# A change to a kernel

A Trainium2 kernel in raw Bass. Each change is traced through the code before it is run; then its result is given, and at the end why.

## The kernel

This version passes the check below. Parts that the changes do not touch are left out, as marked.

~~~python
from contextlib import ExitStack
import concourse.bass as bass
from concourse import mybir
F32 = mybir.dt.float32
F32R = mybir.dt.float32r
I32 = mybir.dt.int32
BF16 = mybir.dt.bfloat16
ALU = mybir.AluOpType
ACT = mybir.ActivationFunctionType
AX = mybir.AxisListType
P = 128
B, S, D = 32, 128, 256
H, DH = 16, 16
DK = D // P
PAIRS = B // 2
# ... lines 16 to 24 left out
UT = TOK
FH = FT // 2
SHARED = B * S // UT
BEFORE = 8
FULL = 2 * B * S // UT - 1
HALF = E + 1
TILES = FULL + HALF
UNITS = SHARED + TILES
ROWS = FULL * UT + HALF * P
ROW = D + 2
SLOTS = ROWS // P
PICKS = 2 * B
CHUNK = 16
PIECE = 4
LATE_SUMS = 9
SENT_BEHIND = 4
SECOND_FROM = 2
KINDS = ("w_gate", "w_up", "w_down")
# ... lines 43 to 49 stand in the diff
        ("qx", 3), ("o1_1", 2), ("to1_0", 2), ("sx", 3), ("tm_0", 4), ("s3_1", 4), ("to1_1", 2), ("turn_h2", 6),
        ("turn_px", 3), ("v3", 4), ("pvx", 3), ("logits", 6), ("s3t_0", 4), ("qk1_0", 0), ("tm_1", 4), ("out1", 2),
        ("s3t_1", 4), ("qk1_1", 0), ("s1_0", 1), ("s1_1", 1), ("pv3_0", 4), ("out3", 5), ("turn_lg", 6),
        ("turn_h", 3), ("pv3_1", 4), ("v1", 0),],
    "act": [
        ("o1hi_1", 3), ("h2e", 7), ("pxe", 4), ("o3_hi", 6), ("v3e", 5), ("ctx_hi", 3), ("lgc", 7), ("exp3_00", 5),
        ("exp3_01", 5), ("exp3_02", 5), ("exp3_03", 5), ("exp3_10", 5), ("exp3_11", 5), ("sq_h", 4), ("exp3_12", 5),
        ("exp3_13", 5), ("norm_h", 4), ("exp1_0", 2), ("h_hi", 4), ("pvc_0", 5), ("exp1_1", 2), ("pvc_1", 5),
        ("t1e_0", 2), ("x1_hi", 3), ("q3_0e", 4), ("t1e_1", 2), ("q3_1e", 4), ("k3_0e", 4), ("k3_1e", 4),
        ("x_hi", 0), ("sq_h2", 6), ("qxe", 3), ("norm_h2", 6), ("o1hi_0", 2), ("expx", 3),],
    "dve": [
        ("max3_0", 5), ("o1e_1", 3), ("o1lo_0", 3), ("maxx", 4), ("qs_0", 5), ("max3_1", 5), ("recx", 4),
        ("o1lo_1", 3), ("z2", 4), ("bn2", 4), ("qs_1", 5), ("qk1_0e", 1), ("y1", 3), ("bn1", 3), ("qk1_1e", 1),
        ("o3_lo", 6), ("max1_0", 2), ("sub1_0", 2), ("max1_1", 2), ("sub1_1", 2), ("x3", 6), ("lge", 7),
        ("den1_0", 2), ("h_lo", 4), ("e3_0", 5), ("r3_0", 5), ("v1e", 1), ("e3_1", 5), ("x1_lo", 3), ("r3_1", 5),
        ("den1_1", 2), ("o1e_0", 2), ("voe", 3),],
    "pool": [
        ("norm_x2", 5), ("root1", 4), ("root_h", 5), ("norm_x1", 4), ("x_lo", 1), ("root_h2", 7), ("o3e_0", 6),
# ... lines 68 to 101 left out
def bank_users():
    last, found = {}, {}
    for it in range(PAIRS + MAX_LAG):
        for job, lag in SCHEDULE["pe"]:
            if 0 <= it - lag < PAIRS:
                found[job, it - lag] = sorted({last[b] for b in BANK[job] if b in last})
                last.update((b, (job, it - lag)) for b in BANK[job])
    return found
def in_order(engine):
    return [(job, it - lag) for it in range(PAIRS + MAX_LAG) for job, lag in SCHEDULE[engine] if 0 <= it - lag < PAIRS]
# ... lines 112 to 116 left out
def phase_a(nc, t, scratch, sem, kept):
    ctx = ExitStack()
    def sb(name, shape, dt=F32):
        return ctx.enter_context(nc.sbuf_tensor(name, shape, dt))
    with ctx:
# ... lines 122 to 177 left out
        x2_x3, h2_in = (kept["late"][:, 2 * D * i:2 * D * (i + 1)].rearrange("p (b d) -> p b d", b=2) for i in range(2))
        h2_t = kept["late"][:, 4 * D:6 * D].rearrange("p (d n) -> p d n", d=DK)
        stats = {n: sb(f"stats_{n}", [P, 2, 6]) for n in ("y1", "z2")}
        mean_var = {n: sb(f"mean_var_{n}", [P, 2, 2]) for n in ("y1", "z2")}
        var_eps = {n: sb(f"var_eps_{n}", [P, 2]) for n in ("y1", "z2", "h", "h2")}
        rstd = {n: sb(f"rstd_{n}", [P, 2]) for n in ("y1", "z2", "h", "h2")}
# ... lines 184 to 190 left out
        factor = {n: p3t[:, i // 2, 4 * (i % 2):4 * (i % 2) + 4, :].rearrange("p h n -> p (h n)").rearrange("p (d n) -> p d n", d=DK)
                  for i, n in enumerate(("xq", "xk", "xv", "xo"))}
# ... lines 193 to 196 left out
        counters = {family: sem(f"{family[0]}_done") for family in sorted(set(FAMILY.values())) if family[0] not in RINGS}
        done = {job: counters[FAMILY[job]] for job in JOBS if job not in RINGS}
        loaded = {job: [sem(f"{job}_{i}") for i in range(BUFS[b])] for job, b in RINGS.items()}
        const_loaded, factor_loaded = sem("const_loaded"), sem("factor_loaded")
        first_loaded, second_loaded, rest_loaded = sem("first_loaded"), sem("second_loaded"), sem("rest_loaded")
        raw_hi_done, raw_lo_done = sem("raw_hi_done"), sem("raw_lo_done")
        factors_ready, product_hi_done, product_done = (sem(n) for n in ("factors_ready", "product_hi_done", "product_done"))
        zeros_set = sem("zeros_set")
        eps_done, half_step_done = sem("eps_done"), sem("half_step_done")
# ... lines 206 to 228 left out
        with nc.Block() as block:
            @block.sync
            def _(sp):
# ... lines 232 to 241 left out
                def step(job, pair):
# ... lines 243 to 256 left out
                    elif job == "store_q1":
                        after(sp, "qk1_0e", pair)
                        after(sp, "qk1_1e", pair)
                        for i, n in enumerate(("q1", "k1")):
# ... lines 261 to 293 left out
                def load_kept():
                    for last in ("qk1_0", "qk1_1", "v1"):
                        after(sp, last, PAIRS - 1)
                    for k, n in enumerate(KINDS):
# ... lines 298 to 301 left out
                for it in range(PAIRS + MAX_LAG):
                    if it == PAIRS + 3:
                        load_kept()
                    for job, lag in SCHEDULE["sp"]:
                        if 0 <= it - lag < PAIRS:
# ... lines 307 to 500 left out
            def _(act):
# ... lines 502 to 506 left out
                def split_products():
                    act.wait_ge(factors_ready, 1)
                    for i, (n, scale) in enumerate((("wqx", D ** -0.5), ("wvo", 1.0))):
# ... lines 510 to 515 left out
                def step(job, pair):
# ... lines 517 to 572 left out
                    elif job in ("norm_h", "norm_h2"):
# ... lines 574 to 576 left out
                        for a in range(2):
                            ins = act.activation(dst[:, a, :], src[:, a, :], ACT.Copy, scale=rstd[name][:, a:a + 1])
# ... lines 579 to 663 left out
            def _(dve):
                def low(i):
                    n = split_order[i]
                    dve.wait_ge(raw_hi_done, i + 1)
                    dve.scalar_tensor_tensor(out=w_lo[n][:, :, :], in0=raw[n], scalar=scales.get(n, 1.0),
                                             in1=w_hi[n][:, :, :].bitcast(F32), op0=ALU.mult, op1=ALU.subtract).then_inc(raw_lo_done, 1)
                def low_products():
# ... lines 671 to 673 left out
                    for i, (n, scale) in enumerate((("wqx", D ** -0.5), ("wvo", 1.0))):
                        dve.wait_ge(product_hi_done, i + 1)
                        dve.scalar_tensor_tensor(out=w_lo[n][:, :, :], in0=psum[:, 512 * i:512 * (i + 1)].rearrange("p (d n) -> p d n", d=DK),
                                                 scalar=scale, in1=w_hi[n][:, :, :].bitcast(F32), op0=ALU.mult, op1=ALU.subtract)\
# ... lines 678 to 691 left out
                def moments(job, name, src, ready, user, pair):
                    after(dve, ready, pair)
                    free(dve, user, pair)
                    for a in range(2):
                        ins = dve.bn_stats(stats[name][:, a, :], src[:, a, :])
                    half_step(ins)
                    for a in range(2):
                        ins = dve.bn_aggr(mean_var[name][:, a, :], stats[name][:, a, :])
                    ins.then_inc(done[job], 1)
                def step(job, pair):
# ... lines 702 to 729 left out
                    elif job in ("o1e_0", "o1e_1"):
# ... lines 731 to 734 left out
                        dve.tensor_tensor(p1[:, a, :].rearrange("p (c d) -> p c d", d=DH),
                                          bank[f"o1_{a}"].rearrange("p (c d) -> p c d", d=DH),
                                          rden1[:, a, :].unsqueeze(2).to_broadcast([P, 32, DH]), ALU.mult).then_inc(done[job], 1)
# ... lines 738 to 767 left out
                    elif job == "z2":
                        after(dve, "pvx", pair)
                        after(dve, "recx", pair)
                        for a in range(2):
                            rows = x1[:, pair % BUFS["x1"], a, :]
                            ins = dve.scalar_tensor_tensor(out=rows, in0=bank["pvx"][:, a * D:(a + 1) * D],
                                                           scalar=rden_x[:, a:a + 1], in1=rows,
                                                           op0=ALU.mult, op1=ALU.add)
# ... lines 776 to 778 left out
                    elif job == "h_lo":
                        after(dve, "h_hi", pair)
                        for dk in range(DK):
                            ins = dve.scalar_tensor_tensor(out=parts["h"][1][:, dk, :], in0=bank["turn_h"][:, dk * TOK:(dk + 1) * TOK],
                                                           scalar=norm1[:, dk:dk + 1], in1=parts["h"][0][:, dk, :].bitcast(F32),
                                                           op0=ALU.mult, op1=ALU.subtract)
# ... lines 785 to 798 left out
                    elif job in ("qs_0", "qs_1"):
# ... lines 800 to 803 left out
                        for half in range(2):
                            ins = dve.scalar_tensor_tensor(out=qs[:, a, half:NG:2, :],
                                                           in0=bank[f"tm_{a}"][:, 0:DK * S].rearrange("p (c n) -> p c n", c=DK),
                                                           scalar=head_mask[:, 1 - half:2 - half],
                                                           in1=q3[:, half:NG:2, a * S:(a + 1) * S], op0=ALU.mult, op1=ALU.add)
                        ins.then_inc(done[job], 1)
                    elif job in ("e3_0", "e3_1"):
                        a = int(job[3])
                        after(dve, f"pvc_{a}", pair)
                        dve.scalar_tensor_tensor(out=rden3[:, a, :], in0=bank[f"pv3_{a}"][:, DK * S:2 * DK * S],
                                                 scalar=head_mask[:, 0:1], in1=rden3[:, a, :], op0=ALU.mult, op1=ALU.add)\
# ... lines 815 to 845 left out
            def _(pool):
                roots = [0]
                def root(job, name, src, scale, eps, ready, user, pair):
# ... lines 849 to 851 left out
                    pool.tensor_scalar(var_eps[name][:, :], src, scale, eps, ALU.mult, ALU.add).then_inc(eps_done, 1)
                    pool.wait_ge(eps_done, roots[0])
                    pool.tensor_tensor(rstd[name][:, :], var_eps[name][:, :], half_power[:, :], ALU.pow).then_inc(done[job], 1)
                def normalize(job, name, src, dst, ready, pair):
                    after(pool, ready, pair)
                    for a in range(2):
                        ins = pool.tensor_scalar(dst[:, a, :], src[:, a, :], mean_var[name][:, a, 0:1], rstd[name][:, a:a + 1],
                                                 ALU.subtract, ALU.mult)
                    ins.then_inc(done[job], 1)
                def step(job, pair):
# ... lines 862 to 875 left out
                    elif job == "root1":
                        root(job, "y1", mean_var["y1"][:, :, 1], 1.0, 1e-5, "bn1", "norm_x1", pair)
                    elif job == "root2":
                        root(job, "z2", mean_var["z2"][:, :, 1], 1.0, 1e-5, "bn2", "norm_x2", pair)
# ... lines 880 to 883 left out
                    elif job == "norm_x1":
                        free(pool, "turn_x1", pair, BUFS["x1"])
                        free(pool, "norm_x2", pair, BUFS["x1"])
                        normalize(job, "y1", x_res[:, pair % BUFS["x_res"], :, :], x1[:, pair % BUFS["x1"], :, :], "root1", pair)
                    elif job == "norm_x2":
                        for user in ("x3", "sum", "norm_h"):
                            free(pool, user, pair, BUFS["x2"])
                        normalize(job, "z2", x1[:, pair % BUFS["x1"], :, :], x2[:, pair % BUFS["x2"], :, :], "root2", pair)
                    elif job in ("o3e_0", "o3e_1"):
# ... lines 893 to 899 left out
                        pool.tensor_tensor(rows, rows, rden3[:, a, :].rearrange("p (g n) -> p g n", g=DK), ALU.mult).then_inc(done[job], 1)
# ... lines 901 to 911 left out
    def all_stored(engine):
        for job in ("store_sum", "store_h2", "store_h2t"):
            after(engine, job, PAIRS - 1)
# ... lines 915 to 919 left out
def phase_b(nc, t, scratch, sem, kept, all_stored, out):
    ctx = ExitStack()
    def sb(name, shape, dt=F32):
        return ctx.enter_context(nc.sbuf_tensor(name, shape, dt))
    with ctx:
        WC = DK * DFF
# ... lines 926 to 932 left out
        acc = sb("acc", [P, B, D])
# ... lines 934 to 949 left out
        y_rows = kept["late"][:, :].rearrange("p (i j d) -> p i j d", i=3, j=2)
# ... lines 951 to 969 left out
        late = spent[:, WC + 4 * ROW:3 * WC]
        more_than = late[:, 0:E * SHARED].rearrange("p (e j) -> p e j", e=E)
        past = late[:, E * SHARED:E * SHARED + TILES * E].rearrange("p (i e) -> p i e", e=E)
# ... lines 973 to 990 left out
        which = sb("which", [P, SLOTS, 2])
# ... lines 992 to 995 left out
        stats = sb("stats_b", [P, B, 6])
        mean_var = sb("mean_var_b", [P, B, 2])
        var_eps = sb("var_eps_b", [P, B])
        rstd = sb("rstd_b", [P, B])
        half_power = sb("half_power_b", [P, B])
        neg_mean = sb("neg_mean", [P, B])
        shift = sb("shift", [P, B])
        gate = [ctx.enter_context(nc.psum_tensor(f"gate{i}", [P, FH * UT], F32)) for i in range(2)]
        up = [ctx.enter_context(nc.psum_tensor(f"up{i}", [P, FH * UT], F32)) for i in range(2)]
        down = [ctx.enter_context(nc.psum_tensor(f"down{i}", [P, 2 * D], F32)) for i in range(2)]
        turned = [ctx.enter_context(nc.psum_tensor(f"turned{i}", [P, DK * UT], F32)) for i in range(2)]
        loaded = sem("b_loaded")
        tokens_loaded = kept["tokens_loaded"]
        weighed, weights_stored = sem("weighed"), sem("weights_stored")
        hits_done, lefts_done, hits_by_row, hits_by_pick = (sem(n) for n in ("hits_done", "lefts_done", "hits_by_row", "hits_by_pick"))
        inverted, inverse_done = sem("inverted"), sem("inverse_done")
        raw_loaded = [sem(f"w_loaded{i}") for i in range(3)]
        rows_loaded = [sem(f"rows_loaded{i}") for i in range(2)]
        w_hi_done, w_lo_done = sem("w_hi_done"), sem("w_lo_done")
        turned_done, tok_hi_done, tok_lo_done = sem("turned_b"), sem("tok_hi_done"), sem("tok_lo_done")
        gate_up_ready, silu_done, prod_done = sem("gate_up_ready"), sem("silu_done"), sem("prod_done")
        act_hi_done, act_lo_done = sem("act_hi_done"), sem("act_lo_done")
        down_ready, down_read = sem("down_ready"), sem("down_read")
        sent = [sem(f"sent{i}") for i in range(3)]
        sums_added = sem("sums_added")
        route, route_max, route_exp, ratio_ready, ratio_exp = (
            sem(n) for n in ("route", "route_max", "route_exp", "ratio_ready", "ratio_exp"))
        chosen_done, ranked, rank_read, table_done = (
            sem(n) for n in ("chosen_done", "ranked", "rank_read", "table_done"))
        ones_b_set, pool_set = sem("ones_b_set"), sem("pool_set")
# ... lines 1026 to 1031 stand in the diff
        KEPT = 16 * len(KINDS)
        def raw_of(use):
            return [kept["weights"][:, k, :] for k in range(3)] if use == 0 else raws[(use - 1) % 3]
        FIRST_TILE, AFTER_TILES = BEFORE, BEFORE + TILES
        ORDER = [*range(FULL - 3 * HALF), *(x for h in range(HALF) for x in (*range(FULL - 3 * (HALF - h), FULL - 3 * (HALF - h) + 3), FULL + h))]
        def tile_of(n):
            return n - FIRST_TILE if FIRST_TILE <= n < AFTER_TILES else None
        def pair_of(n):
            return n if n < FIRST_TILE else n - TILES
        def weights_of(n):
            i = tile_of(n)
            return (ws_hi, ws_lo) if i is None else (we_hi[:, i % 2], we_lo[i % 2])
        def split_count(n, kind):
            i = tile_of(n)
            return kind + 1 if i is None else 3 + 3 * i + kind + 1
        def gate_at(k):
            return 2 * k + 1
        def up_at(k):
            return 2 * k + 2
        first_results, second_results = (scratch["results"][i * P * B:(i + 1) * P * B, :].rearrange("(p b) d -> p b d", p=P) for i in range(2))
        def parts_of(n):
            i = tile_of(n)
            return 2 if i is None or ORDER[i] < FULL else 1
        def is_half(n):
# ... lines 1056 to 1061 stand in the diff
            return 16 * sum(parts_of(FIRST_TILE + k) for k in range(i % 3, i, 3))
        def rows_upto(i):
            return 16 * sum(parts_of(FIRST_TILE + k) for k in range(i % 2, i + 1, 2))
        def block_of(i):
            return min(ORDER[i], FULL) * UT // P + max(ORDER[i] - FULL, 0)
        def turned_upto(n):
            return tile_of(n) + 1
        def used(b, n):
            return b[:, 0:FH * P * parts_of(n)]
        def low_products(k):
            n = k // 2
            if is_half(n):
                return half_lo_done, halves_upto(n)
            return act_lo_done, k + 1 - 2 * halves_upto(n)
        def product_read(k):
            n = k // 2
            return (act_turned, halves_upto(n)) if is_half(n) else low_products(k)
        with nc.Block() as block:
            @block.sync
            def _(sp):
# ... lines 1082 to 1088 left out
                def load_expert(i):
                    e = sp.value_load(expert_table[0:1, ORDER[i]:ORDER[i] + 1], min_val=1, max_val=E)
                    for k, n in enumerate(KINDS):
# ... lines 1092 to 1095 left out
                sp.dma_start(scratch["h2"][:, :, D:ROW], choice_weights[:, :, :]).then_inc(weights_stored, 16)
                load_unit(3, 3)
                sp.wait_ge(table_done, 1)
                load_expert(0)
                for u in range(4, BEFORE):
                    load_unit(u, u)
                sp.wait_ge(inverse_done, 1)
                load_expert(1)
                load_expert(2)
                for u in range(BEFORE, BEFORE + 2):
                    load_unit(u, u)
                for i in range(2, TILES):
                    if i == LATE_SUMS:
                        sp.dma_start(acc[:, 2 * BEFORE:B, :], scratch["sum"][:, 2 * BEFORE:B, :]).then_inc(loaded, 16)
                    if i + 1 < TILES:
                        sp.wait_ge(w_lo_done, split_count(FIRST_TILE + i - 2, 2))
                        load_expert(i + 1)
# ... lines 1113 to 1119 stand in the diff
            def _(pe):
                def turn(n):
                    i = tile_of(n)
                    if i is None:
                        return
                    pe.wait_ge(rows_loaded[i % 2], rows_upto(i))
                    src = slot_rows[:, i % 2, :, :]
                    if n >= 2:
                        pe.wait_ge(tok_lo_done, n - 1)
                        if is_half(n - 2):
                            pe.wait_ge(half_lo_done, halves_upto(n - 2))
                    for dk in range(DK):
                        for j in range(parts_of(n)):
                            mm = pe.transpose(turned[n % 2][:, dk * UT + j * P:dk * UT + (j + 1) * P],
                                              src[:, j, dk * P:(dk + 1) * P], ident[:, :])
                    mm.then_inc(turned_done, 1)
                def gate_up(n, h):
# ... lines 1137 to 1142 left out
                    for kind, bank in ((0, gate[h]), (1, up[h])):
# ... lines 1144 to 1146 left out
                        if is_half(n):
                            for m, (wp, hp, dk) in enumerate(terms):
# ... lines 1149 to 1151 left out
                        else:
                            for fi, (m, (wp, hp, dk)) in ((x, y) for x in range(FH) for y in enumerate(terms)):
                                f = h * FH + fi
                                mm = pe.matmul(bank[:, fi * UT:(fi + 1) * UT], wp[:, kind, dk * DFF + f * P:dk * DFF + (f + 1) * P],
                                               hp[:, n % 2, dk, :], start=(m == 0), stop=(m == 3 * DK - 1))
                        mm.then_inc(gate_up_ready, 1)
                def turn_products(n):
                    pe.wait_ge(prod_done, 2 * n + 2)
                    for f in range(FT):
                        mm = pe.transpose(turned[n % 2][:, f * P:(f + 1) * P], prod[:, f // FH, f % FH * P:(f % FH + 1) * P], ident[:, :])
                    mm.then_inc(act_turned, 1)
                def down_unit(n):
                    w_hi, w_lo = weights_of(n)
                    pe.wait_ge(w_lo_done, split_count(n, 2))
                    pe.wait_ge(*low_products(2 * n + 1))
                    if n >= 2:
                        pe.wait_ge(down_read, n - 1)
                    for j in range(parts_of(n)):
                        m = 0
# ... lines 1171 to 1178 stand in the diff
                    for q in chunks:
                        pe.wait_ge(lefts_done, q + 1)
                        pe.wait_ge(hits_by_row, q * CHUNK // B + 1)
                        pe.wait_ge(hits_by_pick, q * CHUNK // B + 1)
                        for k in range(q * CHUNK, (q + 1) * CHUNK):
                            mm = pe.matmul(table, lefts[:, k, :], spread[:, k, :], start=(k == 0), stop=(k == PICKS - 1))
                    mm.then_inc(inverted, 1)
                def count_choices():
                    pe.wait_ge(loaded, 16 * 3)
                    pe.wait_ge(ones_b_set, 1)
                    pe.wait_ge(chosen_done, 1)
                    picks = chosen[:, :, :].rearrange("p e b -> p (e b)")
                    pe.matmul(down[1][:, 0:E * B], tri[:, :], picks, start=True, stop=True)
                    pe.matmul(down[1][:, E * B:2 * E * B], ones[:, :], picks, start=True, stop=True).then_inc(ranked, 1)
                for n in range(UNITS):
                    gate_up(n, 0)
                    if n == 1:
                        count_choices()
# ... lines 1197 to 1207 left out
                    elif tokens_first(n):
                        if n > FIRST_TILE:
                            down_unit(n - 1)
                        if n + 1 < UNITS:
                            turn(n + 1)
                        gate_up(n, 1)
                    else:
                        gate_up(n, 1)
                        if n + 1 < UNITS:
# ... lines 1217 to 1222 left out
                down_unit(UNITS - 1)
            @block.scalar
            def _(act):
                def split(n, kind):
# ... lines 1227 to 1230 left out
                    if i is not None and i >= 2:
                        if kind < 2:
                            act.wait_ge(gate_up_ready, up_at(2 * n - 3))
                        else:
                            act.wait_ge(down_ready, n - 1)
                    act.activation(w_hi[:, kind, :], raw_of(use)[kind], ACT.Copy).then_inc(w_hi_done, 1)
                def token_hi(n):
# ... lines 1238 to 1246 left out
                    for dk in range(DK):
                        ins = act.activation(tok_hi[:, n % 2, dk, 0:width], turned[n % 2][:, dk * UT:dk * UT + width], ACT.Copy,
# ... lines 1249 to 1256 left out
                def product_hi(n, h):
                    k = 2 * n + h
                    act.wait_ge(prod_done, k + 1)
                    if n >= 2:
                        act.wait_ge(down_ready, n - 1)
                    act.activation(act_hi[:, n % 2, h * FH:(h + 1) * FH, :], prod[:, h, :].rearrange("p (f n) -> p f n", f=FH), ACT.Copy).then_inc(act_hi_done, 1)
                def half_hi(n):
                    act.wait_ge(act_turned, halves_upto(n))
                    act.wait_ge(down_ready, n - 1)
                    act.activation(act_hi[:, n % 2, :, 0:P], turned[n % 2][:, :].rearrange("p (f n) -> p f n", f=FT), ACT.Copy)\
                       .then_inc(act_hi_done, 2)
                def weigh_tile(n):
                    i = tile_of(n)
                    act.wait_ge(down_ready, n + 1)
                    if i == 0:
                        act.wait_ge(down_read, FIRST_TILE)
# ... lines 1273 to 1275 left out
                    for j in range(parts_of(n)):
                        ins = act.activation(y_rows[:, i % 3, j, :], down[n % 2][:, j * D:(j + 1) * D], ACT.Copy,
                                             scale=slot_weights[:, i, j:j + 1])
                    ins.then_inc(down_read, 1)
                def normalize(ranks):
                    for k in ranks:
                        pair = FINISH[k]
                        act.wait_ge(rstd_b_done, k // 2 + 1)
                        for n in range(2 * pair, 2 * pair + 2):
                            ins = act.activation(acc[:, n, :], acc[:, n, :], ACT.Identity, bias=shift[:, n:n + 1],
                                                 scale=rstd[:, n:n + 1])
                        ins.then_inc(norm_done, 1)
# ... lines 1288 to 1303 left out
                def split_next(n, kind):
                    if n + 1 < UNITS and tile_of(n + 1) is not None:
                        split(n + 1, kind)
                def tokens_next(n):
                    if n + 1 < UNITS:
                        token_hi(n + 1)
                for n in range(UNITS):
# ... lines 1311 to 1336 left out
                        product_hi(n, 0)
                        if n == AFTER_TILES:
                            weigh_tile(n - 1)
                        silu_half(n, 1)
                        split_next(n, 2)
                        product_hi(n, 1)
                        if FIRST_TILE < n < AFTER_TILES:
                            weigh_tile(n - 1)
                    else:
                        product_hi(n, 0)
                        split_next(n, 1)
                        silu_half(n, 1)
                        tokens_next(n)
                        product_hi(n, 1)
                        if n < AFTER_TILES:
                            weigh_tile(n - 1)
                        split_next(n, 2)
# ... lines 1354 to 1360 stand in the diff
                def step_of_route(instruction):
                    own[0] += 1
                    instruction.then_inc(route, 1)
                    dve.wait_ge(route, own[0])
                def wide(x):
                    return x[:, :].unsqueeze(2).to_broadcast([P, B, E])
                def best(n):
                    top = f"top{n + 1}"
                    step_of_route(dve.tensor_reduce(rows[top][:, :], pr[:, :, :], AX.X, ALU.max))
                    step_of_route(dve.tensor_tensor(eq[:, :, :], pr[:, :, :], wide(rows[top]), ALU.is_equal))
                    step_of_route(dve.scalar_tensor_tensor(out=eq[:, :, :], in0=eq[:, :, :], scalar=-float(E),
                                                           in1=expert_iota, op0=ALU.mult, op1=ALU.add))
                    step_of_route(dve.tensor_reduce(rows["at"][:, :], eq[:, :, :], AX.X, ALU.min))
                    step_of_route(dve.tensor_tensor(one_hot[n][:, :, :], eq[:, :, :], wide(rows["at"]), ALU.is_equal))
                def choose_first():
                    dve.wait_ge(loaded, 16 * 3)
                    dve.wait_ge(route_exp, 1)
                    step_of_route(dve.tensor_reduce(rows["sum"][:, :], pr[:, :, :], AX.X, ALU.add))
                    step_of_route(dve.reciprocal(rows["sum"][:, :], rows["sum"][:, :]))
                    step_of_route(dve.tensor_tensor(pr[:, :, :], pr[:, :, :], wide(rows["sum"]), ALU.mult))
                    best(0)
                def choose_second():
                    step_of_route(dve.scalar_tensor_tensor(out=pr[:, :, :], in0=one_hot[0][:, :, :], scalar=-2.0,
                                                           in1=pr[:, :, :], op0=ALU.mult, op1=ALU.add))
# ... lines 1385 to 1393 left out
                def count_tiles():
                    dve.wait_ge(ranked, 1)
                    before = down[1][:, 0:E * B]
                    total = down[1][:, E * B:2 * E * B]
                    step_of_route(dve.tensor_tensor_scan(out=upto, data0=c["restart"], data1=total, initial=0.0,
                                                         op0=ALU.mult, op1=ALU.add))
# ... lines 1400 to 1408 left out
                    def upto_of(dst, src):
                        step_of_route(dve.tensor_tensor_scan(out=f[dst], data0=c["ones"], data1=f[src], initial=0.0,
                                                             op0=ALU.mult, op1=ALU.add))
                    step_of_route(dve.tensor_reduce(f["full"], more_than[:, :, :], AX.X, ALU.add))
                    step_of_route(dve.scalar_tensor_tensor(out=f["rest"], in0=f["full"], scalar=-float(UT), in1=count,
                                                           op0=ALU.mult, op1=ALU.add))
# ... lines 1415 to 1419 left out
                    step_of_route(dve.tensor_tensor(f["grown"], f["grown"], f["large"], ALU.mult))
                    step_of_route(dve.scalar_tensor_tensor(out=f["half"], in0=f["rest"], scalar=0.0, in1=f["large"],
                                                           op0=ALU.is_gt, op1=ALU.add))
                    step_of_route(dve.scalar_tensor_tensor(out=f["half"], in0=f["grown"], scalar=-2.0, in1=f["half"],
                                                           op0=ALU.mult, op1=ALU.add))
                    step_of_route(dve.tensor_tensor(f["full"], f["full"], f["grown"], ALU.add))
                    upto_of("full_upto", "full")
                def find_slots():
                    f = {n: x[:, :] for n, x in few.items()}
                    step_of_route(dve.tensor_scalar(f["over"], f["full_upto"], float(FULL), 2.0, ALU.is_gt, ALU.mult))
                    step_of_route(dve.tensor_tensor(f["half"], f["half"], f["over"], ALU.add))
                    step_of_route(dve.tensor_tensor(few["half"][:, 1:E], few["half"][:, 1:E], few["over"][:, 0:E - 1], ALU.subtract))
                    step_of_route(dve.tensor_tensor_scan(out=f["half_upto"], data0=c["ones"], data1=f["half"], initial=0.0,
                                                         op0=ALU.mult, op1=ALU.add))
                    step_of_route(dve.tensor_scalar(f["full_rows"], f["full"], float(UT), None, ALU.mult))
                    step_of_route(dve.scalar_tensor_tensor(out=f["full_base"], in0=f["full_upto"], scalar=float(UT), in1=f["full_rows"],
                                                           op0=ALU.mult, op1=ALU.subtract))
                    step_of_route(dve.tensor_tensor(f["half_base"], f["half_upto"], f["half"], ALU.subtract))
                    step_of_route(dve.tensor_scalar(f["half_base"], f["half_base"], float(P), float(FULL * UT), ALU.mult, ALU.add))
                    step_of_route(dve.scalar_tensor_tensor(out=f["half_base"], in0=f["full_upto"], scalar=-float(UT), in1=f["half_base"],
                                                           op0=ALU.mult, op1=ALU.add))
# ... lines 1441 to 1444 left out
                    step_of_route(dve.tensor_tensor(further, further, by_token("half_base"), ALU.mult))
                    step_of_route(dve.tensor_tensor(slot[:, :, :], slot[:, :, :], by_token("full_base"), ALU.add))
                    step_of_route(dve.tensor_tensor(slot[:, :, :], slot[:, :, :], further, ALU.add))
                    for n in range(2):
                        step_of_route(dve.tensor_tensor(eq[:, :, :], one_hot[n][:, :, :],
                                                        slot[:, :, :].rearrange("p e b -> p b e"), ALU.mult))
                        step_of_route(dve.tensor_reduce(slot_of[:, n, :], eq[:, :, :], AX.X, ALU.add))
                def find_blocks():
# ... lines 1453 to 1455 left out
                    step_of_route(dve.scalar_tensor_tensor(out=slot_place[:, :, :], in0=slot_block[:, :, :], scalar=-float(P),
                                                           in1=slot_of[:, :, :], op0=ALU.mult, op1=ALU.add))
# ... lines 1458 to 1465 left out
                def read_inverse():
                    dve.wait_ge(inverted, len(INVERT))
                    table = turned[(FIRST_TILE + 1) % 2]
                    by_row, by_pick = table[:, 0:SLOTS], table[:, SLOTS:2 * SLOTS]
                    v = {n: x[:, :] for n, x in inverse.items()}
                    dve.tensor_copy(v["to"], by_pick).then_inc(route, 1)
# ... lines 1472 to 1475 left out
                    dve.scalar_tensor_tensor(out=v["token"], in0=by_row, scalar=float(B), in1=v["to"], op0=ALU.mult, op1=ALU.add)\
                       .then_inc(route, 1)
                    dve.tensor_tensor(v["dump"], v["none"], c["dump"], ALU.mult).then_inc(route, 1)
                    own[0] += 3
                    step_of_route(dve.tensor_tensor(which[:, :, 0], v["none"], v["second"], ALU.add))
                    dve.tensor_scalar(which[:, :, 0], which[:, :, 0], -1.0, 1.0, ALU.mult, ALU.add).then_inc(route, 1)
                    own[0] += 1
                    step_of_route(dve.scalar_tensor_tensor(out=v["token"], in0=v["second"], scalar=-float(B), in1=v["token"],
                                                           op0=ALU.mult, op1=ALU.add))
                    dve.tensor_scalar(source_row[:, :], v["token"], -1.0, 0.0, ALU.add, ALU.max).then_inc(inverse_done, 1)
                    step_of_route(dve.scalar_tensor_tensor(out=v["to"], in0=v["second"], scalar=float(B * S), in1=v["token"],
                                                           op0=ALU.mult, op1=ALU.add))
                    step_of_route(dve.tensor_scalar(v["to"], v["to"], -1.0, None, ALU.add))
                    dve.tensor_tensor(result_row[:, :], v["to"], v["dump"], ALU.add).then_inc(inverse_done, 1)
                def weigh_slots(i):
                    parts, at = parts_of(FIRST_TILE + i), block_of(i)
                    dve.wait_ge(rows_loaded[i % 2], rows_upto(i))
                    step_of_route(dve.tensor_tensor(weighing[:, 0:parts, :], slot_rows[:, i % 2, 0:parts, D:ROW],
                                                    which[:, at:at + parts, :], ALU.mult))
# ... lines 1495 to 1504 left out
                def weigh():
# ... lines 1506 to 1509 left out
                    dve.tensor_tensor(second, rows["ratio"][:, :], first, ALU.mult).then_inc(weighed, 1)
# ... lines 1511 to 1517 left out
                def token_lo(n):
# ... lines 1519 to 1526 left out
                    for dk in range(DK):
                        ins = dve.scalar_tensor_tensor(out=tok_lo[:, n % 2, dk, 0:width], in0=turned[n % 2][:, dk * UT:dk * UT + width],
                                                       scalar=norm2[:, dk:dk + 1], in1=tok_hi[:, n % 2, dk, 0:width].bitcast(F32),
                                                       op0=ALU.mult, op1=ALU.subtract)
                    ins.then_inc(tok_lo_done, 1)
                def product(n, h):
# ... lines 1533 to 1537 left out
                    dve.tensor_tensor(used(prod[:, h, :], n), used(silu[:, h, :], n), used(up[h][:, :], n), ALU.mult).then_inc(prod_done, 1)
                def half_lo(n):
                    dve.wait_ge(act_hi_done, 2 * n + 2)
                    dve.tensor_tensor(act_lo[:, n % 2, :, 0:P], turned[n % 2][:, :].rearrange("p (f n) -> p f n", f=FT),
# ... lines 1542 to 1546 left out
                def read_down(n):
                    dve.wait_ge(down_ready, n + 1)
                    src = down[n % 2][:, :].rearrange("p (j d) -> p j d", j=2)
                    pair = acc[:, 2 * pair_of(n):2 * pair_of(n) + 2, :]
                    if n < FIRST_TILE:
                        dve.tensor_copy(pair, src).then_inc(down_read, 1)
                    else:
                        dve.wait_ge(down_read, n)
                        dve.wait_ge(total_loaded[total_of[pair_of(n)]], 32)
                        dve.tensor_tensor(pair, src, pair, ALU.add).then_inc(down_read, 1)
                def moments(pair):
                    if pair < FIRST_TILE:
                        dve.wait_ge(total_loaded[total_of[pair]], 32)
                    else:
                        dve.wait_ge(down_read, pair + TILES + 1)
                    for n in range(2 * pair, 2 * pair + 2):
                        ins = dve.bn_stats(stats[:, n, :], acc[:, n, :])
                    step_of_route(ins)
                    for n in range(2 * pair, 2 * pair + 2):
                        ins = dve.bn_aggr(mean_var[:, n, :], stats[:, n, :])
                    ins.then_inc(var_done, 1)
                def finish(ranks):
                    for k in ranks:
                        moments(FINISH[k])
                ROUTING = {(0, 0): (choose_second,), (0, 1): (weigh, count_tiles), (1, 0): (find_slots,), (1, 1): (find_blocks, place),
                           (2, 0): (lambda: hit_blocks(0),), (2, 1): (lambda: hit_blocks(1),), (3, 0): (lambda: hit_places(0),),
                           (3, 1): (lambda: hit_places(1),), (4, 0): (lambda: hit_places(2),), (4, 1): (lambda: hit_places(3),),
                           (5, 1): (read_inverse,)}
                largest()
                token_lo(0)
                for kind in range(3):
                    split_lo(0, kind)
                choose_first()
                def split_next(n, kind):
                    if n + 1 < UNITS and tile_of(n + 1) is not None:
                        split_lo(n + 1, kind)
                def tokens_next(n):
                    if n + 1 < UNITS:
# ... lines 1585 to 1590 stand in the diff
                        tokens_next(n)
                        product_lo(n, 0)
                        for part in ROUTING.get((n, 0), ()):
                            part()
                        product(n, 1)
                        product_lo(n, 1)
                        for part in ROUTING.get((n, 1), ()):
                            part()
                    elif n == FIRST_TILE - 1:
                        split_next(n, 0)
                        product_lo(n, 0)
                        read_down(n - 2)
                        product(n, 1)
                        product_lo(n, 1)
                        split_next(n, 1)
                        read_down(n - 1)
                        tokens_next(n)
                        split_next(n, 2)
# ... lines 1609 to 1619 left out
                        split_next(n, 2)
                    elif tokens_first(n):
                        split_next(n, 0)
                        tokens_next(n)
                        split_next(n, 1)
                        product_lo(n, 0)
                        product(n, 1)
                        if n == FIRST_TILE:
                            read_down(n - 1)
                        split_next(n, 2)
                        product_lo(n, 1)
                    else:
                        split_next(n, 0)
                        product_lo(n, 0)
                        product(n, 1)
                        tokens_next(n)
                        split_next(n, 1)
# ... lines 1637 to 1649 stand in the diff
                pool.memset(half_power[:, :], -0.5).then_inc(pool_set, 1)
                pool.wait_ge(loaded, 16 * 3)
                for half in range(2):
                    pool.wait_ge(hits_done, half + 1)
                    for at in range(half * B, (half + 1) * B, PIECE):
                        picks = slice(at, at + PIECE)
                        ins = pool.tensor_tensor(spread[:, picks, SLOTS:2 * SLOTS], hits[:, picks, :],
                                                 c["pick"][:, picks].unsqueeze(2).to_broadcast([P, PIECE, SLOTS]), ALU.mult)
                    ins.then_inc(hits_by_pick, 1)
                all_stored(pool)
                pool.wait_ge(weights_stored, 16)
                pool.wait_ge(inverse_done, 2)
                by_token = scratch["h2"].rearrange("p b d -> (p b) d")
                def fetch_tile(i):
                    if i >= 2:
                        pool.wait_ge(tok_lo_done, FIRST_TILE + i - 1)
                    for j in range(parts_of(FIRST_TILE + i)):
# ... lines 1667 to 1670 left out
                def send_tile(i):
                    pool.wait_ge(down_read, FIRST_TILE + i + 1)
# ... lines 1673 to 1677 left out
                for i in range(TILES + SENT_BEHIND):
# ... lines 1679 to 1684 left out
                    if k % 2 == 1 and k // 2 < BEFORE:
                        b = slice(k // 2 * 2, k // 2 * 2 + 2)
                        pool.dma_start(acc[:, b, :], scratch["sum"][:, b, :], accum_op=ALU.add).then_inc(sums_added, 16)
# ... lines 1688 to 1691 left out
                def add_results(which, g):
                    b = slice(2 * TOTALS[g][0], 2 * TOTALS[g][-1] + 2)
                    if which == 1:
                        pool.wait_ge(total_loaded[g], 16)
                    pool.dma_start(acc[:, b, :], (first_results, second_results)[which][:, b, :], accum_op=ALU.add).then_inc(total_loaded[g], 16)
# ... lines 1697 to 1702 left out
                def root(k):
                    n = slice(2 * FINISH[2 * k], 2 * FINISH[2 * k] + 4)
                    pool.wait_ge(var_done, 2 * k + 2)
                    pool.tensor_scalar(neg_mean[:, n], mean_var[:, n, 0], -1.0, None, ALU.mult)
                    pool.tensor_scalar(var_eps[:, n], mean_var[:, n, 1], 1.0, 1e-5, ALU.mult, ALU.add).then_inc(eps_b_done, 1)
                    pool.wait_ge(eps_b_done, 2 * k + 1)
                    pool.tensor_tensor(rstd[:, n], var_eps[:, n], half_power[:, n], ALU.pow).then_inc(eps_b_done, 1)
                    pool.wait_ge(eps_b_done, 2 * k + 2)
                    pool.tensor_tensor(shift[:, n], neg_mean[:, n], rstd[:, n], ALU.mult).then_inc(rstd_b_done, 1)
                for k in range(PAIRS // 2):
                    root(k)
def decoder(nc, t, out):
    scratch = {
# ... lines 1716 to 1718 left out
        "h2": nc.dram_tensor("h2_scratch", (P, B, ROW), F32, kind="Internal").ap(),
        "h2t": nc.dram_tensor("h2t_scratch", (PAIRS, P, DK, TOK), F32, kind="Internal").ap(),
# ... lines 1721 to 1723 left out
    with ExitStack() as ctx:
        def sem(name):
            return ctx.enter_context(nc.semaphore(name))
        def sb(name, shape):
            return ctx.enter_context(nc.sbuf_tensor(name, shape, F32))
# ... lines 1729 to 1731 left out
        kept = {"room": freed("kept_room", [P, 3, DK * DFF]),
                "weights": sb("kept_weights", [P, 3, DK * DFF]),
                "ident": sb("ident", [P, P]), "norm2": sb("norm2", [P, DK]), "logit": sb("logit", [P, B, E]),
                "tokens": sb("kept_tokens", [P, 2, DK, TOK]), "tokens_loaded": [sem(f"tokens_loaded{i}") for i in range(2)],
                "late": sb("kept_late", [P, 6 * D]), "loaded": sem("kept_loaded")}
        all_stored = phase_a(nc, t, scratch, sem, kept)
        phase_b(nc, t, scratch, sem, kept, all_stored, out)
# ... lines 1739 to 1809 left out
~~~

## The check

Each version is built for the chip and then run in the instruction-level simulator with its race detector on. The run must end, and the outputs must be finite and agree with the reference within bounds. A version can fail by a data race, a semaphore race, a deadlock, NaN or inf, wrong values, a read of memory that it has not written, or a refusal by the build. The simulator fills memory that was never written with NaN and refuses most reads of bytes that still belong to an earlier tile.

## Change 1, to the kernel above

~~~diff
--- before.py
+++ after.py
@@ -43,7 +43,7 @@
 OTHER_HALF = [*range(DH, 2 * DH), *range(DH)]
 FINISH = (8, 9, 0, 1, 2, 3, 10, 11, 4, 5, 6, 7, 12, 13, 14, 15)
 FINISHED = (0, 0, 0, 2, 4, 8, 12, 14)
-NORMALIZED = (0, 0, 0, 0, 2, 4, 8, 12)
+NORMALIZED = (0, 0, 0, 0, 0, 4, 8, 12)
 SCHEDULE = {
     "pe": [
         ("t1_0", 2), ("turn_x1", 3), ("q3", 4), ("t1_1", 2), ("k3", 4), ("o1_0", 2), ("vo", 3), ("s3_0", 4),
@@ -1026,6 +1026,7 @@
         TOTALS = [range(8, 10), range(10, 13), range(0, 4), range(4, BEFORE), range(13, PAIRS)]
         total_of = {pair: g for g, pairs in enumerate(TOTALS) for pair in pairs}
         total_loaded = [sem(f"total_loaded{g}") for g in range(len(TOTALS))]
+        last_norm_done = sem("last_norm_done")
         act_turned, half_lo_done = sem("act_turned"), sem("half_lo_done")
         var_done, eps_b_done, rstd_b_done, norm_done, out_stored = (
             sem(n) for n in ("var_done", "eps_b_done", "rstd_b_done", "norm_done", "out_stored"))
@@ -1056,6 +1057,10 @@
             return parts_of(n) == 1
         def tokens_first(n):
             return n == FIRST_TILE or is_half(n - 1)
+        def down_rows(n, j):
+            if n == UNITS - 1 and j == 1:
+                return turned[0][:, 0:D]
+            return down[n % 2][:, j * D:(j + 1) * D]
         def halves_upto(n):
             return sum(is_half(k) for k in range(FIRST_TILE, n + 1))
         def sent_upto(i):
@@ -1113,7 +1118,10 @@
                 for u in range(BEFORE + 2, PAIRS):
                     load_unit(u, u + TILES)
                 for k, pair in enumerate(FINISH):
-                    sp.wait_ge(norm_done, k + 1)
+                    if k < PAIRS - 1:
+                        sp.wait_ge(norm_done, k + 1)
+                    else:
+                        sp.wait_ge(last_norm_done, 1)
                     sp.dma_start(out[:, 2 * pair:2 * pair + 2, :], acc[:, 2 * pair:2 * pair + 2, :]).then_inc(out_stored, 16)
                 sp.wait_ge(out_stored, 16 * PAIRS)
             @block.tensor
@@ -1171,8 +1179,10 @@
                         for ap, wp in ((act_hi, w_hi), (act_hi, w_lo), (act_lo, w_hi)):
                             for f in range(FT):
                                 m += 1
-                                mm = pe.matmul(down[n % 2][:, j * D:(j + 1) * D], ap[:, n % 2, f, j * P:(j + 1) * P],
+                                mm = pe.matmul(down_rows(n, j), ap[:, n % 2, f, j * P:(j + 1) * P],
                                                wp[:, 2, f * D:(f + 1) * D], start=(m == 1), stop=(m == 3 * FT))
+                        if n == UNITS - 1 and j == 0:
+                            mm.then_inc(down_ready, 1)
                     mm.then_inc(down_ready, 1)
                 def invert(chunks):
                     table = turned[(FIRST_TILE + 1) % 2][:, 0:2 * SLOTS]
@@ -1354,7 +1364,7 @@
                     late = n - AFTER_TILES
                     if late >= 1:
                         normalize(range(NORMALIZED[late - 1], NORMALIZED[late]))
-                normalize(range(NORMALIZED[-1], PAIRS))
+                normalize(range(NORMALIZED[-1], PAIRS - 1))
             @block.vector
             def _(dve):
                 own = [0]
@@ -1585,6 +1595,8 @@
                         token_lo(n + 1)
                 for n in range(UNITS):
                     product(n, 0)
+                    if n == UNITS - 1:
+                        read_down(n - 2)
                     if n < FIRST_TILE - 1:
                         if n >= 2:
                             read_down(n - 2)
@@ -1637,13 +1649,28 @@
                         product_lo(n, 1)
                         split_next(n, 2)
                     late = n - AFTER_TILES
-                    if late >= 2:
+                    if late >= 2 and n < UNITS - 1:
                         read_down(n - 2)
+                    if n == UNITS - 1:
+                        read_down(n - 1)
                     if late >= 1:
                         finish(range(FINISHED[late - 1], FINISHED[late]))
-                read_down(UNITS - 2)
-                read_down(UNITS - 1)
-                finish(range(FINISHED[-1], PAIRS))
+                finish(range(FINISHED[-1], PAIRS - 1))
+                last = range(2 * FINISH[-1], 2 * FINISH[-1] + 2)
+                for j, b in enumerate(last):
+                    dve.wait_ge(down_ready, UNITS + j)
+                    dve.wait_ge(total_loaded[total_of[FINISH[-1]]], 32)
+                    dve.tensor_tensor(acc[:, b, :], down_rows(UNITS - 1, j), acc[:, b, :], ALU.add)\
+                       .then_inc(down_read, 1)
+                    dve.wait_ge(down_read, UNITS + j)
+                    ins = dve.bn_stats(stats[:, b, :], acc[:, b, :])
+                    step_of_route(ins)
+                    ins = dve.bn_aggr(mean_var[:, b, :], stats[:, b, :])
+                ins.then_inc(var_done, 1)
+                dve.wait_ge(rstd_b_done, PAIRS // 2)
+                for b in last:
+                    ins = dve.tensor_scalar(acc[:, b, :], acc[:, b, :], rstd[:, b:b + 1], shift[:, b:b + 1], ALU.mult, ALU.add)
+                ins.then_inc(last_norm_done, 1)
             @block.gpsimd
             def _(pool):
                 pool.memset(ones[:, :], 1.0).then_inc(ones_b_set, 1)
~~~

### Trace

1. Hunks in order.
- `NORMALIZED[4]` goes from 2 to 0.
- A new semaphore `last_norm_done` is added.
- `down_rows(n, j)` sends the last unit's j=1 output to `turned[0][:, 0:D]`.
- SP's store of rank 15 waits on `last_norm_done` instead of `norm_done`.
- `down_unit` writes through `down_rows`, with one extra `down_ready` increment after j=0 of the last unit.
- ACT's closing `normalize` stops at rank 14.
- At n = UNITS-1, DVE runs `read_down(n - 2)` earlier and `read_down(n - 1)` inside the loop.
- The DVE tail handles pair 15 row by row and normalizes it itself.

2. Numbers. SHARED = 4096/256 = 16, BEFORE = 8, FULL = 31, TILES = 32+E and UNITS = 48+E. AFTER_TILES = 8+TILES, so eight late units carry pairs 8 to 15, with `late` 0 to 7. UNITS-1 is pair 15 and UNITS-3 is pair 13. E is not printed; if it is even, UNITS-1 is odd, so that unit's `down` bank is `down[1]`.

3. `NORMALIZED`. At late=4 the range (0,0) is empty, and at late=5 it is ranks 0 to 3. These need `rstd_b_done` of 2, hence ranks 0 to 3 from DVE, which `FINISHED[4]` = 4 supplies at late=4. Late=6 takes ranks 4 to 7, and `FINISHED[5]` = 8; late=7 takes 8 to 11, and `FINISHED[6]` = 12. Consecutive ranges still join: 0-4, 4-8, 8-12, then 12-15. Inside the loop, ACT's `normalize` waits for Pool's `root`, which waits for DVE work of an earlier unit; no cycle appears here.

4. PE's last unit. `pe.wait_ge(down_read, n - 1)` asks for UNITS-2, meaning units 0 to UNITS-3 are read. `down[1]` was last used by UNITS-3, so the j=0 write is guarded, provided DVE performs that read without needing this unit's down output. The read is placed right after `product(UNITS-1, 0)`, which does not need this unit's down output.

5. Is `turned[0]` free when j=1 is written? `turn(n)` returns for non-tiles, and `turn_products` is for half tiles, so the last uses belong to tile units, at most AFTER_TILES-1. A full tile's `turned` is read by `token_hi` and then by `token_lo`, whose operand `tok_hi` ties it to the ACT read. `turn` itself waits `tok_lo_done` before reuse; the exact `gate_up` waits are left out. For a half tile, `down_unit` waits `low_products(2n+1)`, that is `half_lo_done`. DVE's `half_lo` waits `act_hi_done` of 2n+2, which ACT's `half_hi` raises after its own read. PE has consumed the operands of every tile by the time late units run, seven units later. The inverse table sits in `turned[1]` and is read at unit 5. Nothing printed reads `turned[0]` after the tiles.

6. Do PE and DVE now meet in a PSUM bank? While DVE reads row 0 from `down[1][:, 0:256]`, PE writes j=1 into `turned[0]`. `gate`, `up`, `down` and `turned` are eight tensors; `turned` has DK*UT = 512 fp32, which is one 2 KiB bank, and `down` has 2*D = 512, also one. The banks differ. The Trainium skill reports a collision only for the same bank and quadrant, so splitting the output away from `down[1]` is what makes the overlap legal. The j=1 group begins with `start=(m == 1)` in its own bank, so it clears no bits of the j=0 group.

7. `down_ready` values. Units 0 to UNITS-2 give UNITS-1. After j=0 of the last unit it is UNITS, after j=1 it is UNITS+1. `parts_of` is 2 for a non-tile, so both occur. The tail waits `UNITS + j`: UNITS for j=0, UNITS+1 for j=1. The inner increment is on the last matmul of j=0 and the outer one on the last of j=1, two different instructions. The increments come from one engine whose matmuls complete in program order, so the count is unambiguous. Other waits, such as `n - 1` and `n + 1` for tiles, stay below these values.

8. DVE order around the end. At n = UNITS-2 the loop does `read_down(UNITS-4)`. At n = UNITS-1, `product(n,0)` is followed by `read_down(UNITS-3)`, which waits `down_ready` of UNITS-2. The PE lines 1217 to 1222 are left out. In the printed shape, `down_unit(n-1)` belongs to iteration n, so `down_unit(UNITS-3)` precedes `gate_up(UNITS-1, 0)`, and the new position asks for something already issued. It also waits `total_loaded[4]` of 32, set by `add_results`. The pool's sequence there is partly left out, but it depends on tile results, and the same wait formerly stood in this same iteration.

9. The next read, `read_down(UNITS-2)`, follows `product_lo(n, 1)`. Its `down_unit` needs unit UNITS-2's own products and `down_read` of UNITS-3, satisfied by UNITS-4's read. It reads the other `down` bank, so PE's subsequent j=0 write into `down[1]` does not touch it. The guarded `late >= 2 and n < UNITS-1` prevents a duplicate read of UNITS-3. Each unit is read exactly once.

10. Moments. At late=7, ranks 12 and 13 are pairs 12 and 13; the latter waits `down_read` of 14+TILES = UNITS-2, already reached. `finish(range(14, 15))` takes pair 14 and waits UNITS-1, reached by the read in step 9. `var_done` is then 15.

11. Tail, b = 30. `tensor_tensor` has one PSUM input and one SBUF input, so the one-PSUM-input rule holds. It raises `down_read` to UNITS; the wait for UNITS covers the same-engine read-after-write into `bn_stats`, which the DVE page warns about. `step_of_route` increments and waits before `bn_aggr` reads `stats`. For b = 31 the values are UNITS+1 and likewise. The second `bn_aggr` raises `var_done` to 16; DVE is strict FIFO, and the first aggregate precedes it by several waits.

12. Could Pool and DVE wait on each other? `root(7)` waits `var_done` of 16, takes columns 28 to 31, and its `shift` instruction raises `rstd_b_done` to 8. DVE waits `PAIRS // 2` = 8 after issuing the sixteenth increment. ACT's rank 14 waits 14//2+1 = 8 too. No circle. Pool's `rstd` is waited through `eps_b_done` before `shift`, so both pointer scalars are complete.

13. The final `tensor_scalar` computes acc*rstd + shift with shift = -mean*rstd, the same formula as ACT's Identity with bias. Both scalars are fp32 [P,1] and all operands start at partition 0. The stats reads of the same rows were waited through `route`. ACT no longer touches rows 30 and 31.

14. Stores. ACT raises `norm_done` 15 times in all; SP waits 1 to 15 for ranks 0 to 14, then `last_norm_done` of 1, raised on the second row's instruction after the first in the strict FIFO. `out_stored` still reaches 16*PAIRS. One semaphore is added; the full total is not printed.

15. Weighing. The riskiest access is the j=1 write to `turned[0]`, closed by PE's waits on the token readers of the last tiles. Next is row 0's early read, closed by the separate bank and `down_ready` of UNITS. No count fails and no cycle was found. Remaining doubt lies in the left-out `gate_up` waits and pool lines. The forecast is a pass.

Verdict before the run: it passes the check (chance of passing: 88 in 100).

### Result

The version passed the check. It also gave the right result on a Trainium2 chip.

## Why change 1 passed

A near version failed with a semaphore race:

~~~text
SemaphoreRace: DVE (I-20379) increments semaphore 253:norm_done from 14 to 15 and is not ordered after SP (I-12895)'s wait for it >= 9, which can be met by Activation (I-18852) (incremented it to 9) and also by this update: on hardware the wait may pass after either.
~~~

From that version to this one:

~~~diff
--- before.py
+++ after.py
@@ -1027,4 +1027,5 @@
         total_of = {pair: g for g, pairs in enumerate(TOTALS) for pair in pairs}
         total_loaded = [sem(f"total_loaded{g}") for g in range(len(TOTALS))]
+        last_norm_done = sem("last_norm_done")
         act_turned, half_lo_done = sem("act_turned"), sem("half_lo_done")
         var_done, eps_b_done, rstd_b_done, norm_done, out_stored = (
@@ -1118,5 +1119,8 @@
                     load_unit(u, u + TILES)
                 for k, pair in enumerate(FINISH):
-                    sp.wait_ge(norm_done, k + 1 if k < PAIRS - 2 else PAIRS)
+                    if k < PAIRS - 1:
+                        sp.wait_ge(norm_done, k + 1)
+                    else:
+                        sp.wait_ge(last_norm_done, 1)
                     sp.dma_start(out[:, 2 * pair:2 * pair + 2, :], acc[:, 2 * pair:2 * pair + 2, :]).then_inc(out_stored, 16)
                 sp.wait_ge(out_stored, 16 * PAIRS)
@@ -1667,5 +1671,5 @@
                 for b in last:
                     ins = dve.tensor_scalar(acc[:, b, :], acc[:, b, :], rstd[:, b:b + 1], shift[:, b:b + 1], ALU.mult, ALU.add)
-                ins.then_inc(norm_done, 1)
+                ins.then_inc(last_norm_done, 1)
             @block.gpsimd
             def _(pool):
~~~

`norm_done` now has one writer. ACT raises it once per rank 0 to 14, in queue order, so SP's `sp.wait_ge(norm_done, k + 1)` means ranks 0 to k are normalized. DVE's last pair raises `last_norm_done`, and SP waits for that 1 before the sixteenth store.

The near version let DVE raise `norm_done` too. Its wait, `k + 1 if k < PAIRS - 2 else PAIRS`, made only the last two stores ask for 16; earlier ones still counted single increments. The message names the pair: DVE's increment from 14 to 15 is not ordered after SP's wait for 9, which ACT's ninth or DVE's can meet.

Nine fits the printed order. DVE's tail needs the last `down_unit`, which needs ACT's `product_hi` of that unit. ACT issues ranks 0 to 7 before it and ranks 8 to 11 after it. So eight ACT increments are certain, and nothing makes DVE wait for the ninth. Had DVE come first, SP would have stored rank 8, pair 4, before ACT normalized it (not run on a chip).

The deciding rule fits the message: an increment that a wait does not count, but that can meet the wait in place of one it counts, must be ordered after the wait or after the increments that it counts. The passing version gave the right result on a chip.

The trace in hindsight. Step 14 decides it: it counts 15 `norm_done` increments "in all" from ACT and gives DVE's its own semaphore. It does not ask what one shared counter would have done, and step 15 instead ranks the `turned[0]` write riskiest.

Step 5 is false where it says "seven units later": the last tile is AFTER_TILES-1 and the last unit AFTER_TILES+7, eight apart. The conclusion stands.

Steps 5 and 8 rested on left-out `gate_up`, PE and Pool lines, and step 2 on an unprinted E. The pass settles those doubts for the simulated run.

To carry over. When a change moves part of a counted job to a second engine, list every engine that increments the counter and check that no lower wait can be met by the newcomer's increment, or give it its own semaphore.
